# Moving the per-batch transpose of the normalised rows from TensorE and PSUM to 32x32 VectorE transposes in SBUF, with stage A's slot table shifted to match

A Trainium2 kernel in raw Bass, reviewed for correctness before it was run.

## The reference

~~~python
import numpy as np
import jax
import jax.numpy as jnp
def _softmax(x, axis=-1):
    return jax.nn.softmax(x, axis=axis)
def _gelu(x):
    return jax.nn.gelu(x, approximate=True)
def _silu(x):
    return jax.nn.silu(x)
def _sigmoid(x):
    return jax.nn.sigmoid(x)
def _layernorm(x, axis=-1, eps=1e-05):
    m = jnp.mean(x, axis=axis, keepdims=True)
    v = jnp.var(x, axis=axis, keepdims=True)
    return (x - m) / jnp.sqrt(v + eps)
def _scatter_add(tgt, idx, src, axis=0):
    return tgt.at[idx].add(src)
def _segment_sum(src, seg, n):
    return jax.ops.segment_sum(src, seg, n)
kernel_name = 'mk_cond_resid_d4_seqx_r4_4c448d'
def setup_inputs(seed: int=0):
    np.random.seed(seed)
    _w = jnp.asarray
    def _rec_inputs():
        import jax
        import jax.numpy as jnp
        _rk = jax.random.key(seed)
        x = -7.109e-05 + 0.9999 * jax.random.normal(jax.random.fold_in(_rk, 1), (4, 512, 256), jnp.float32)
        _lenS = 512 - jax.random.randint(jax.random.fold_in(_rk, 7), (4,), 0, max(1, 512 // 4) + 1, jnp.int32)
        _lenS2 = 512 - jax.random.randint(jax.random.fold_in(_rk, 8), (4,), 0, max(1, 512 // 4) + 1, jnp.int32)
        itok_B_0_8 = jax.random.randint(jax.random.fold_in(_rk, 11), (4,), 0, 9, jnp.int32)
        itok_B_0_7 = jax.random.randint(jax.random.fold_in(_rk, 12), (4,), 0, 8, jnp.int32)
        itok_B_0_2 = jax.random.randint(jax.random.fold_in(_rk, 13), (4,), 0, 3, jnp.int32)
        return (x, itok_B_0_8, itok_B_0_7, itok_B_0_2)
    x, itok_B_0_8, itok_B_0_7, itok_B_0_2 = _rec_inputs()
    def _L0_cond_setup():
        import jax, jax.numpy as jnp
        import numpy as np
        LN_EPS = 1e-05
        key = jax.random.key(seed)
        ks = jax.random.split(key, 8)
        B, S, H, A, L = (32, 512, 256, 64, 10)
        return {'hidden_states': jax.random.normal(ks[0], (B, S, H), dtype=jnp.float32), 'language_ids': jax.random.randint(ks[1], (B,), 0, L, dtype=jnp.int64), 'W1': jax.random.normal(ks[2], (L, H, A), dtype=jnp.float32) * (1.0 / np.sqrt(H)), 'b1': jnp.zeros((L, A), dtype=jnp.float32), 'W2': jax.random.normal(ks[3], (L, A, H), dtype=jnp.float32) * (1.0 / np.sqrt(A)), 'b2': jnp.zeros((L, H), dtype=jnp.float32), 'gamma': jnp.ones((L, H), dtype=jnp.float32), 'beta': jnp.zeros((L, H), dtype=jnp.float32)}
    _L0_cond_all = _L0_cond_setup()
    _L0_cond_in = {k: v for k, v in _L0_cond_all.items() if k in ('W1', 'b1', 'W2', 'b2', 'gamma', 'beta')}
    del _L0_cond_all
    def _L1_cond_setup():
        import jax, jax.numpy as jnp
        import numpy as np
        S, O, H = (8, 256, 256)
        B, N = (32, 128)
        key = jax.random.key(seed)
        k1, k2, k3, k4 = jax.random.split(key, 4)
        x = jax.random.normal(k1, (B, N, H), dtype=jnp.float32)
        subject_id = jax.random.randint(k2, (B,), 0, S)
        wbound = jnp.sqrt(2.0 / 6.0) * jnp.sqrt(3.0 / H)
        weight = jax.random.uniform(k3, (S, O, H), minval=-wbound, maxval=wbound, dtype=jnp.float32)
        bbound = 1.0 / jnp.sqrt(H)
        bias = jax.random.uniform(k4, (S, O), minval=-bbound, maxval=bbound, dtype=jnp.float32)
        return {'x': x, 'subject_id': subject_id, 'weight': weight, 'bias': bias}
    _L1_cond_all = _L1_cond_setup()
    _L1_cond_in = {k: v for k, v in _L1_cond_all.items() if k in ('weight', 'bias')}
    del _L1_cond_all
    def _L2_cond_setup():
        import jax, jax.numpy as jnp
        import numpy as np
        B, S, D, F, E = (8, 256, 256, 1024, 4)
        def _dense(x, wi, wo):
            return jax.nn.relu(x @ wi) @ wo
        key = jax.random.key(seed)
        ks = jax.random.split(key, 10)
        scale = 0.02
        return {'hidden_states': jax.random.normal(ks[0], (B, S, D), jnp.float32), 'type_idx': jax.random.randint(ks[1], (B,), 0, 3, jnp.int32), 'expert_wi': jax.random.normal(ks[2], (E, D, F), jnp.float32) * scale, 'expert_wo': jax.random.normal(ks[3], (E, F, D), jnp.float32) * scale, 'share_wi': jax.random.normal(ks[4], (3, D, F), jnp.float32) * scale, 'share_wo': jax.random.normal(ks[5], (3, F, D), jnp.float32) * scale, 'gate_vecs': jnp.array([[0.22, 0.22, 0.2, 0.2], [0.2, 0.22, 0.22, 0.2], [0.2, 0.2, 0.22, 0.22]], jnp.float32), 'gate_w1': jax.random.normal(ks[6], (4 * D, D), jnp.float32) * scale, 'gate_w2': jax.random.normal(ks[7], (D, 4), jnp.float32) * scale}
    _L2_cond_all = _L2_cond_setup()
    _L2_cond_in = {k: v for k, v in _L2_cond_all.items() if k in ('expert_wi', 'expert_wo', 'share_wi', 'share_wo', 'gate_vecs', 'gate_w1', 'gate_w2')}
    del _L2_cond_all
    def _L3_cond_setup():
        import jax, jax.numpy as jnp
        import numpy as np
        NEG_INF = -1e+30
        key = jax.random.key(seed)
        k1, k2, k3, k4, k5 = jax.random.split(key, 5)
        B, S, D, A = (16, 256, 256, 64)
        hidden = jax.random.normal(k1, (B, S, D), dtype=jnp.float32)
        W1 = jax.random.normal(k2, (D, A), dtype=jnp.float32) / np.sqrt(D)
        b1 = jax.random.normal(k3, (A,), dtype=jnp.float32) * 0.01
        v = jax.random.normal(k4, (A,), dtype=jnp.float32) / np.sqrt(A)
        prompt_type_ids = jax.random.randint(k5, (B,), 0, 3, dtype=jnp.int32)
        return {'hidden': hidden, 'W1': W1, 'b1': b1, 'v': v, 'prompt_type_ids': prompt_type_ids}
    _L3_cond_all = _L3_cond_setup()
    _L3_cond_in = {k: v for k, v in _L3_cond_all.items() if k in ('W1', 'b1', 'v')}
    del _L3_cond_all
    return {'x': x, 'itok_B_0_8': itok_B_0_8, 'itok_B_0_7': itok_B_0_7, 'itok_B_0_2': itok_B_0_2, 'L0_cond_W1': _L0_cond_in['W1'], 'L0_cond_b1': _L0_cond_in['b1'], 'L0_cond_W2': _L0_cond_in['W2'], 'L0_cond_b2': _L0_cond_in['b2'], 'L0_cond_gamma': _L0_cond_in['gamma'], 'L0_cond_beta': _L0_cond_in['beta'], 'L1_cond_weight': _L1_cond_in['weight'], 'L1_cond_bias': _L1_cond_in['bias'], 'L2_cond_expert_wi': _L2_cond_in['expert_wi'], 'L2_cond_expert_wo': _L2_cond_in['expert_wo'], 'L2_cond_share_wi': _L2_cond_in['share_wi'], 'L2_cond_share_wo': _L2_cond_in['share_wo'], 'L2_cond_gate_vecs': _L2_cond_in['gate_vecs'], 'L2_cond_gate_w1': _L2_cond_in['gate_w1'], 'L2_cond_gate_w2': _L2_cond_in['gate_w2'], 'L3_cond_W1': _L3_cond_in['W1'], 'L3_cond_b1': _L3_cond_in['b1'], 'L3_cond_v': _L3_cond_in['v']}
def reference(x, itok_B_0_8, itok_B_0_7, itok_B_0_2, L0_cond_W1, L0_cond_b1, L0_cond_W2, L0_cond_b2, L0_cond_gamma, L0_cond_beta, L1_cond_weight, L1_cond_bias, L2_cond_expert_wi, L2_cond_expert_wo, L2_cond_share_wi, L2_cond_share_wo, L2_cond_gate_vecs, L2_cond_gate_w1, L2_cond_gate_w2, L3_cond_W1, L3_cond_b1, L3_cond_v):
    import jax
    import jax.numpy as jnp
    def _L0_cond_ref(hidden_states, language_ids, W1, b1, W2, b2, gamma, beta):
        import jax, jax.numpy as jnp
        import numpy as np
        LN_EPS = 1e-05
        w1 = W1[language_ids]
        w2 = W2[language_ids]
        h = jnp.einsum('bsh,bha->bsa', hidden_states, w1) + b1[language_ids][:, None, :]
        h = jax.nn.relu(h)
        adapted = jnp.einsum('bsa,bah->bsh', h, w2) + b2[language_ids][:, None, :]
        x = hidden_states + adapted
        mean = jnp.mean(x, axis=-1, keepdims=True)
        var = jnp.mean(jnp.square(x - mean), axis=-1, keepdims=True)
        normed = (x - mean) * jax.lax.rsqrt(var + LN_EPS)
        return normed * gamma[language_ids][:, None, :] + beta[language_ids][:, None, :]
    def _L1_cond_ref(x, subject_id, weight, bias):
        import jax, jax.numpy as jnp
        import numpy as np
        S, O, H = (8, 256, 256)
        B, N = (32, 128)
        W = weight[subject_id]
        b = bias[subject_id]
        y = jnp.einsum('bnh,boh->bno', x, W) + b[:, None, :]
        return y
    def _L2_cond_ref(hidden_states, type_idx, expert_wi, expert_wo, share_wi, share_wo, gate_vecs, gate_w1, gate_w2):
        import jax, jax.numpy as jnp
        import numpy as np
        B, S, D, F, E = (8, 256, 256, 1024, 4)
        def _dense(x, wi, wo):
            return jax.nn.relu(x @ wi) @ wo
        s0 = _dense(hidden_states, share_wi[0], share_wo[0])
        s1 = _dense(hidden_states, share_wi[1], share_wo[1])
        s2 = _dense(hidden_states, share_wi[2], share_wo[2])
        idx_a = type_idx
        idx_b = type_idx + 1
        out_a = jnp.einsum('bsf,bfd->bsd', jax.nn.relu(jnp.einsum('bsd,bdf->bsf', hidden_states, expert_wi[idx_a])), expert_wo[idx_a])
        out_b = jnp.einsum('bsf,bfd->bsd', jax.nn.relu(jnp.einsum('bsd,bdf->bsf', hidden_states, expert_wi[idx_b])), expert_wo[idx_b])
        p = jax.nn.softmax(gate_vecs / 0.1, axis=-1)
        wa = p[type_idx, idx_a][:, None, None]
        wb = p[type_idx, idx_b][:, None, None]
        expert_out = out_a * wa + out_b * wb
        gi = jnp.concatenate([expert_out[:, 0], s0[:, 0], s1[:, 0], s2[:, 0]], axis=-1)
        g = jax.nn.softmax(jax.nn.relu(gi @ gate_w1) @ gate_w2, axis=-1)
        out = expert_out * g[:, 0, None, None] + s0 * g[:, 1, None, None] + s1 * g[:, 2, None, None] + s2 * g[:, 3, None, None]
        return out
    def _L3_cond_ref(hidden, W1, b1, v, prompt_type_ids):
        import jax, jax.numpy as jnp
        import numpy as np
        NEG_INF = -1e+30
        B, S, D = hidden.shape
        attn_in = jnp.tanh(jnp.einsum('bsd,da->bsa', hidden, W1) + b1)
        scores = jnp.einsum('bsa,a->bs', attn_in, v)
        idx = jnp.arange(S)
        j = idx[:, None]
        l = idx[None, :]
        prefix_m = l <= j
        postfix_m = l >= j
        cloze_m = l != j
        pt = prompt_type_ids[:, None, None]
        mask = jnp.where(pt == 0, prefix_m[None], jnp.where(pt == 1, postfix_m[None], cloze_m[None]))
        masked_scores = jnp.where(mask, scores[:, None, :], NEG_INF)
        p = jax.nn.softmax(masked_scores, axis=-1)
        cnt = jnp.sum(mask, axis=-1).astype(hidden.dtype)
        pooled = jnp.einsum('bjl,bld->bjd', p, hidden) / cnt[..., None]
        return pooled
    x = x + _L0_cond_ref(x, itok_B_0_8, L0_cond_W1, L0_cond_b1, L0_cond_W2, L0_cond_b2, L0_cond_gamma, L0_cond_beta)
    x = x + _L1_cond_ref(x, itok_B_0_7, L1_cond_weight, L1_cond_bias)
    x = x + _L2_cond_ref(x, itok_B_0_2, L2_cond_expert_wi, L2_cond_expert_wo, L2_cond_share_wi, L2_cond_share_wo, L2_cond_gate_vecs, L2_cond_gate_w1, L2_cond_gate_w2)
    x = x + _L3_cond_ref(x, L3_cond_W1, L3_cond_b1, L3_cond_v, itok_B_0_2)
    return x
_drawn_inputs = setup_inputs
def setup_inputs(seed=0):
    import zlib
    import numpy as np
    out = dict(_drawn_inputs(seed))
    spreads = {'L0_cond_b1': (0.0, 0.267),
     'L0_cond_b2': (0.0, 0.1),
     'L0_cond_gamma': (1.0, 0.2),
     'L0_cond_beta': (0.0, 0.1)}
    factors = {'L1_cond_bias': 3.563,
     'L2_cond_expert_wi': 4.949,
     'L2_cond_expert_wo': 4.105,
     'L2_cond_gate_vecs': 44.819,
     'L2_cond_gate_w1': 8.0,
     'L2_cond_gate_w2': 8.0,
     'L3_cond_W1': 13.357,
     'L3_cond_b1': 64.0,
     'L3_cond_v': 3.926}
    for name, (base, spread) in spreads.items():
        noise = np.random.default_rng([zlib.crc32(name.encode()), seed]).standard_normal(out[name].shape)
        drawn = base * np.exp(spread * noise) if base else spread * noise
        out[name] = jnp.asarray(drawn.astype(out[name].dtype))
    for name, factor in factors.items():
        out[name] = (out[name] * factor).astype(out[name].dtype)
    return out
~~~

## The kernel before

This version passed the check below.

Parts that the change does not touch are left out, as marked.

~~~python
from contextlib import ExitStack
import concourse.bass as bass
from concourse import mybir
ALU = mybir.AluOpType
ACT = mybir.ActivationFunctionType
AX = mybir.AxisListType
F32 = mybir.dt.float32
F32R = mybir.dt.float32r
BF16 = mybir.dt.bfloat16
I32 = mybir.dt.int32
P = 128
NEG = -1e30
LN_EPS = 1e-5
GATE_TEMP = 0.1
class Steps:
    def __init__(self, sem, names, first=0):
        self.sem, self.names, self.first = sem, names.split(), first
    def at(self, i, name):
        return i * len(self.names) + (self.names.index(name) + 1 - self.first * len(self.names))
def cond_resid_program(
    nc, x, lang_id, subj_id, type_id,
    L0_W1, L0_b1, L0_W2, L0_b2, L0_gamma, L0_beta,
# ... lines 23 to 25 left out
):
    B, S, D = x.shape
    KD = D // P
    R = S // P
    A = L0_W1.shape[2]
    F = L2_share_wi.shape[2]
    CH = F // P
    NETS = 2 + L2_share_wi.shape[0]
    NG = NETS - 1
    SLOTS = NETS * CH
    PAIRS = SLOTS // 2
    RING = 5
    AHEAD = 3
    HALVES = 2 * NETS
    HP = CH // 4
    NT = L2_gate_vecs.shape[0]
    NE = L2_gate_vecs.shape[1]
    assert 2 * A == P
    assert PAIRS % RING == 0 and HALVES % 2 == 0 and HP == 2
    A_SLOT = dict(w1=20, blocks=20, xT=22, w2=25, subj_blocks=25, hid=26, subj_w=27, adapt=28, stats=29, xb=31, norm=30, normT=32, x1_hi=33, x1_lo=35, y=36, base=37)
    GATE_SUM = {23: 0, 27: 1, 38: 2}
    C_SLOT = dict(gate_split=0, gate=2, gate_scores=1, logits=2, gates=3, comb=3, x3_split=7, row_blocks=8, mask=9, att=10, scores=12, prefix=13, suffix=14,
                  max=15, val=15, edge=16, exp=17, split=18, tsum=20, out=22)
    HB = 3
    LAG = HB - 1
    NET_AT = (2, 0, 1, 3, 4)
    GROUP_AT = (0, 1, 1, 2, 3)
    GROUP_FIRST = (0, CH, 3 * CH, 4 * CH)
    GROUP_END = (CH, 3 * CH, 4 * CH, 5 * CH)
    GATE_OF = (1, 0, 2, 3)
    GROUP_BANKS = ((1, 0), (2, 0), (1, 0), (2, 0))
    LATE_TSUM = SLOTS - CH
    HS = S // 2
    HALF0_END = SLOTS - CH // 2 - 1
    END_BASE, END_GATE = SLOTS // 2 + 2, HALF0_END + 2
    WARM_XT, WARM_SUBJ = 6, 3
    with ExitStack() as ctx:
        def sb(name, shape, dt=F32):
            return ctx.enter_context(nc.sbuf_tensor(name, shape, dt))
        def psum(name, shape):
            return ctx.enter_context(nc.psum_tensor(name, shape, F32))
        def sem(name):
            return ctx.enter_context(nc.semaphore(name))
        def f32(ap):
            return ap.bitcast(F32)
        ident = sb("ident", [P, P])
        ones = sb("ones", [P, P])
        ones_r = sb("ones_r", [P, P], F32R)
        rel_sign = sb("rel_sign", [P, P], BF16)
        G = 32
# ... lines 76 to 91 left out
        NPAR = 6 + R
# ... lines 93 to 105 left out
        ONE_HI, ONE_LO = A, A + G
# ... lines 107 to 164 left out
        VW = D + 2
# ... lines 166 to 187 left out
        gate_w2_rows = values_end[:, 0:NG, 0:D]
        GATE_COPIES = P.bit_length() - 1
        assert NG <= R
        wgt = sb("wgt", [P, 2, S])
        wgt_st = sb("wgt_st", [P, S], F32R)
        prob = sb("prob", [P, 2, S])
        tile_exp, products = wgt[:, 1], (prob[:, 1], norm[:, 0:2].rearrange("p r d -> p (r d)"))
        prob_hi = sb("prob_hi", [P, S], F32R)
        prob_lo = sb("prob_lo", [P, S], F32R)
        den = sb("den", [P, R])
        rden = sb("rden", [P, R])
        den_late = sb("den_late", [P, R])
        rden_late = sb("rden_late", [P, R])
        out_rows = sb("out_rows", [P, R, D])
        first_subj_wT = out_rows[:, 0:KD]
        BK = 32
        x_blocks, xT = next_x2T, x1T
        subj_blocks, subj_wT = subj_w, norm[:, 0:KD]
        row_blocks = netT[:, NG - 1].rearrange("p k s -> p (k s)")
        ps_hid = psum("ps_hid", [P, HB, S])
        ps_net = psum("ps_net", [P, 3, S])
        ps_side = psum("ps_side", [P, 2, S])
        types_in, small_in, gate_in = sem("types_in"), sem("small_in"), sem("gate_in")
        gate_row_in, gate_rows_in = sem("gate_row_in"), sem("gate_rows_in")
        x0_in = [sem("x0_in0"), sem("x0_in1")]
        blocks_in, rows_in, x_in, subj_in, subj_b_in, out_stored = sem("blocks_in"), sem("rows_in"), sem("x_in"), sem("subj_in"), sem("subj_b_in"), sem("out_stored")
        w1_in, b1_in, b2_in, w2_in, beta_in, gamma_in = sem("w1_in"), sem("b1_in"), sem("b2_in"), sem("w2_in"), sem("beta_in"), sem("gamma_in")
        raw_in = [sem("raw_in0"), sem("raw_in1")]
        zeros_ready, const_ready, const_step, rel_ready, att_w_ready = (
            sem("zeros_ready"), sem("const_ready"), sem("const_step"), sem("rel_ready"), sem("att_w_ready"))
        par_step, par_exp_done, mix_ready = sem("par_step"), sem("par_exp_done"), sem("mix_ready")
        x2_hi_ready, x2_lo_ready = sem("x2_hi_ready"), sem("x2_lo_ready")
        w_hi_ready, w_lo_ready, end_wo_lo_ready = sem("w_hi_ready"), sem("w_lo_ready"), sem("end_wo_lo_ready")
        first_wi_hi, first_wi_lo = sem("first_wi_hi"), sem("first_wi_lo")
        hid_done, hid_hi_ready, hid_lo_ready = sem("hid_done"), sem("hid_hi_ready"), sem("hid_lo_ready")
        net_chunk_done = sem("net_chunk_done")
        base_ready = sem("base_ready")
        end_row_ready = sem("end_row_ready")
        evac_act = Steps(sem("evac_act"), "g0 g1 g2 g3")
        evac_dve = Steps(sem("evac_dve"), "g0 g1 g2 g3")
        a_pe = Steps(sem("a_pe"), "hid adapt0 adapt1 normT0 normT1 y0 y1", 1)
        a_act = Steps(sem("a_act"), "xhi0 xhi1 hid_below hid_up subj_w_hi x1hi0 x1hi1", 1)
        a_dve = Steps(sem("a_dve"), "w1_hi xT0 xT1 xlo0 xlo1 w2_hi w2_up b2_hi b2_lo subj_wT hid_sum hid_hi hid_lo subj_w_lo sum0 sum1 stats sums mean var_eps "
                                    "norm xb0 xb1 x1T0 x1T1 x1lo0 x1lo1 x2T0 x2T1", 1)
        a_pool = Steps(sem("a_pool"), "w1_lo w2_lo rstd", 1)
        p_pe = Steps(sem("p_pe"), "xT0 xT1 hid0 adapt0 adapt1 hid1 adapt2 adapt3 subj_wT normT0 normT1 y0 y1")
        p_act = Steps(sem("p_act"), "xT0 xT1 hid0 xb0 hid1 xb1 norm0 subj_wT norm1")
        p_dve = Steps(sem("p_dve"), "stats0 sum1 stats1 aggr0 var_eps0 stats2 norm0 sum3 stats3 aggr1 var_eps1 x1T00 x1T01 norm1 x1T10 x1T11")
        p_pool = Steps(sem("p_pool"), "rstd0 shift0 rstd1 shift1")
        gate_sum = Steps(sem("gate_added"), "g0k0 g0k1 g1k0 g1k1 g2k0 g2k1 g3k0 g3k1")
        c_pe = Steps(sem("c_pe"), "gate_row att score_row tsum out0 out1 out2 out3")
        c_act = Steps(sem("c_act"), "gate_exp x3hi0 x3hi1 att_below att tile_exp wgt exp tsum_hi")
        c_dve = Steps(sem("c_dve"), "gate_hi gate_lo gate_scores gate_max gate_rec gates comb00 comb10 comb01 comb11 comb02 comb12 comb03 comb13 x3lo0 x3lo1 row_blocks mask "
                                    "att_sum att_hi att_lo diag score_col prefix max1 suffix tops top neg_top sel own bias max2 val_hi val_lo arg sums sum_columns den_hi den_lo "
                                    "wgt_hi phi plo wgt_lo tsum_lo den0 rden0 out0 out1 den1 rden1 out2 out3")
        e_pe = Steps(sem("e_pe"), "gate_h logits att0 att1 score_row0 score_row1 rows0 rows1 score_col tsum out0 out1 out2 out3")
        e_act = Steps(sem("e_act"), "last0 gate_h gate_exp gated0 gated1 att0 att1 rows0 rows1 score_col edge wgt0 wgt_hi0 exp0 tsum wgt1 wgt_hi1 exp1 late2 late3")
        e_dve = Steps(sem("e_dve"), "mask gate_max gate_rec gates comb0 comb1 comb2 comb3 mid last10 last11 ones prefix0 prefix1 suffix "
                                    "tops top below sel max10 own max20 bias arg0 max11 max21 arg1 late_den0 late_rden0 late_den1 late_rden1 tsum_lo "
                                    "late0 late1 den0 den1 rden0 out0 out1 den2 den3 rden1 out2 out3")
        e_pool = Steps(sem("e_pool"), "comb0 comb1 wgt_lo0 wgt_lo1 late2 late3")
        block = ctx.enter_context(nc.Block())
        def c_steps(i, final):
# ... lines 251 to 277 left out
        LATE = B - 2
# ... lines 279 to 302 left out
        def _(sp):
            lang_row, subj_row, type_row = (a.rearrange("(o b) -> o b", o=1) for a in (lang_id, subj_id, type_id))
            def load_blocks(dst, src, sem):
                for k in range(KD):
                    for a in range(P // BK):
                        cols, part = slice(k * P + a * BK, k * P + (a + 1) * BK), slice(a * BK, (a + 1) * BK)
                        sp.dma_start(dst[part, k].rearrange("p (c e) -> p c e", e=BK),
                                     src[:, :, cols].rearrange("o (c j) e -> j (o c) e", j=BK)).then_inc(sem, 16)
            def place_rows(i):
                sp.wait_ge(c_dve.sem, c_dve.at(i, "row_blocks"))
# ... lines 313 to 320 left out
            def load_params(i):
                lang = sp.value_load(lang_row[0:1, bass.ds(i, 1)], min_val=0, max_val=L0_W1.shape[0] - 1)
                la = bass.ds(lang, 1)
                with nc.allow_non_contiguous_dma(reason="a few vectors, one element to a partition"):
                    sp.dma_start(w1[:], L0_W1[la].rearrange("o (k p) a -> p (o k) a", p=P)).then_inc(w1_in, 16)
                    sp.dma_start(b1[:], L0_b1[la].rearrange("o a -> a o")).then_inc(b1_in, 16)
                    sp.dma_start(b2[ONE_HI:ONE_HI + 1], L0_b2[la]).then_inc(b2_in, 16)
                    sp.dma_start(w2[:], L0_W2[la].rearrange("o a d -> (o a) d")).then_inc(w2_in, 16)
                    sp.dma_start(beta[:], L0_beta[la].rearrange("o (k p) -> p (o k)", p=P)).then_inc(beta_in, 16)
                    sp.dma_start(gamma[:], L0_gamma[la].rearrange("o (k p) -> p (o k)", p=P)).then_inc(gamma_in, 16)
            def load_subject(i):
                subj = sp.value_load(subj_row[0:1, bass.ds(i, 1)], min_val=0, max_val=L1_weight.shape[0] - 1)
# ... lines 333 to 412 left out
        def _(pe):
# ... lines 414 to 453 left out
            def stage_a(slot, i, after_c):
                if slot == A_SLOT["hid"]:
# ... lines 456 to 459 left out
                    pe.wait_ge(a_pool.sem, a_pool.at(i, "w1_lo"))
                    product_both(ps_side[:, 0], w1_st, (a_dve.sem, a_dve.at(i, "xlo1"))).then_inc(a_pe.sem, 1)
                if slot == A_SLOT["adapt"]:
                    for t in range(2):
# ... lines 464 to 467 left out
                        else:
                            pe.wait_ge(a_dve.sem, a_dve.at(i, "subj_w_lo"))
                        adapt_half(ps_side[:, t], t).then_inc(a_pe.sem, 1)
                if 0 <= slot - A_SLOT["y"] < KD:
                    o = slot - A_SLOT["y"]
                    pe.wait_ge(a_act.sem, a_act.at(i, "x1hi0"))
                    product(ps_side[:, o], [(subj_wT_hi[:, k, o * P:(o + 1) * P], subj_wT_lo[:, k, o * P:(o + 1) * P],
                                             opT_hi[:, k], opT_lo[:, k]) for k in range(KD)],
                            (a_dve.sem, a_dve.at(i, "x1lo1")), (a_act.sem, a_act.at(i, "x1hi1"))).then_inc(a_pe.sem, 1)
            def prologue():
                warm = ps_hid[:, 2]
# ... lines 479 to 500 left out
            def adapter_hidden(h):
                pe.wait_ge(p_act.sem, p_act.at(0, f"xT{h}"))
                if h == 0:
                    pe.wait_ge(w1_in, 16)
# ... lines 505 to 507 left out
            def adapted_rows(r):
                if r % 2 == 0:
                    if r == 2:
                        pe.wait_ge(p_act.sem, p_act.at(0, "hid0"))
                    mm(adapted_bank(r), ident[:], x_rows[:, r], start=True, stop=False)
                    pe.wait_ge(p_act.sem, p_act.at(0, f"hid{r // 2}"))
                    if r == 0:
                        pe.wait_ge(zeros_ready, 3)
# ... lines 516 to 518 left out
            def normalised_rows(h):
                pe.wait_ge(p_act.sem, p_act.at(0, f"xb{h}"))
                pe.wait_ge(p_dve.sem, p_dve.at(0, f"norm{h}"))
                pe.wait_ge(p_act.sem, p_act.at(0, f"norm{h}"))
                transpose_half(ps_side[:, h], norm, h).then_inc(p_pe.sem, 1)
            def x2_part(h, o):
                for k in range(KD):
                    if o == 0:
                        pe.wait_ge(p_dve.sem, p_dve.at(0, f"x1T{h}{k}"))
                    last = mm(ps_net[:, h, o * HS:(o + 1) * HS], first_subj_wT[:, k, o * P:(o + 1) * P], x1T[:, k, rows_half(h)],
                              start=(o == 0 and k == 0), stop=(k == KD - 1), skip_group_check=True)
# ... lines 530 to 554 left out
                return last
            def transpose_rows(t, bank):
                for r in (2 * t, 2 * t + 1):
                    for k in range(KD):
                        c = (r % 2) * D + k * P
                        last = nc.tensor.transpose(bank[:, c:c + P], x3T[:, k, r * P:(r + 1) * P], ident[:])
                return last
            def stage_c(slot, i):
                if slot == C_SLOT["gate"]:
                    pe.wait_ge(a_dve.sem, a_dve.at(i + 1, "x2T0"))
                    pe.wait_ge(att_w_ready, 1)
                    pe.wait_ge(c_dve.sem, c_dve.at(i, "gate_lo"))
                    gate_row().then_inc(c_pe.sem, 1)
                if slot == C_SLOT["att"]:
                    pe.wait_ge(att_w_ready, 2)
                    pe.wait_ge(c_act.sem, c_act.at(i, "x3hi1"))
                    product_both(ps_side[:, 0], att_w_st, (c_dve.sem, c_dve.at(i, "x3lo1"))).then_inc(c_pe.sem, 1)
                attention(slot, i, False)
            def normalised(slot, i):
                if 0 <= slot - A_SLOT["normT"] < KD:
                    k = slot - A_SLOT["normT"]
                    pe.wait_ge(a_dve.sem, a_dve.at(i, "norm"))
                    for r in range(R):
                        last = nc.tensor.transpose(ps_side[:, k, r * P:(r + 1) * P], norm[:, r, k * P:(k + 1) * P], ident[:])
                    last.then_inc(a_pe.sem, 1)
            def score_row(slot, i):
                if slot == C_SLOT["scores"]:
                    row = score_banks(False)[0]
                    pe.wait_ge(c_dve.sem, c_dve.at(i, "att_lo"))
                    mm(row, att_v_lo[:], att_split[:], start=True, stop=False)
                    mm(row, att_v_hi[:], att_split[:], start=False, stop=True).then_inc(c_pe.sem, 1)
            def attention(slot, i, final):
                if slot == (LATE_TSUM if i == LATE else C_SLOT["tsum"]):
                    tile_sums(i)
                if 0 <= slot - C_SLOT["out"] < 2 and i != LATE:
                    t = 2 * (slot - C_SLOT["out"])
                    pooled((t, t + 1), i, "loop")
            def tile_sums(i):
                pe.wait_ge(c_dve.sem, c_dve.at(i, "sum_columns"))
                for k in range(KD):
                    last = nc.tensor.transpose(tsum_bank(False)[:, k * P:(k + 1) * P], sum_columns[:, k], ident[:])
                last.then_inc(c_pe.sem, 1)
            def pooled(tiles, i, mode):
# ... lines 598 to 682 left out
            def second_product_halved(b, q):
                net, tiles, c = NG - 1, chunks(q, True), q % (CH // 2)
                w, half = tiles[0][0] % RING, int(q > HALF0_END)
                if c == 0:
                    bank_free(b, net, half)
                def term(wo, hid, n, k, start=False, stop=False):
                    return mm(ps_net[:, GROUP_BANKS[net][half], k * HS:(k + 1) * HS], wo[:, w, n, k * P:(k + 1) * P], hid[:, ring(b, q), tiles[n][3]],
                              start=start, stop=stop, skip_group_check=True)
# ... lines 691 to 702 left out
            def second_product(b, q, first, halved):
# ... lines 704 to 709 left out
                for k in range(KD):
                    if opens:
                        bank_free(b, net, k)
                    cols, dst = slice(k * P, (k + 1) * P), ps_net[:, GROUP_BANKS[net][k]]
                    mm(dst, wo_hi[:, w, q % 2, cols], hid_hi[:, slot], start=opens, stop=False)
                    mm(dst, wo_lo[:, w, q % 2, cols], hid_hi[:, slot], start=False, stop=False)
                pe.wait_ge(hid_lo_ready, b * SLOTS + q + 1)
                for k in range(KD):
                    cols, dst = slice(k * P, (k + 1) * P), ps_net[:, GROUP_BANKS[net][k]]
                    last = mm(dst, wo_hi[:, w, q % 2, cols], hid_lo[:, slot], start=False, stop=closes)
                last.then_inc(net_chunk_done, 1)
            def batch(b, first, last):
                for q in range(SLOTS):
                    first_product(b, q, first, last)
                    if not first and (not last or q < C_SLOT["out"] or q == LATE_TSUM):
                        stage_c(q, b - 1)
                    if not last:
                        stage_a(q, b + 1, not first)
                    if last and q == END_GATE:
                        last_gates(q)
                    for s in second_slots(q, last):
                        second_product(b, s, first, last)
                    if not last:
                        normalised(q, b + 1)
                    if not first:
                        score_row(q, b - 1)
                    if last and q == END_GATE:
                        last_gates(q + 1)
                if last:
                    second_product(b, SLOTS - 1, first, last)
            prologue()
            batch(0, True, False)
            for b in range(1, B - 1):
                batch(b, False, False)
            batch(B - 1, False, True)
            last_attention()
        @block.scalar
        def _(act):
            fn = nc.scalar.activation
            def stage_a(slot, i, after_c):
                if 0 <= slot - A_SLOT["xT"] < KD:
                    k = slot - A_SLOT["xT"]
                    act.wait_ge(a_dve.sem, a_dve.at(i, f"xT{k}"))
                    if after_c:
                        act.wait_ge(c_pe.sem, c_pe.at(i - 2, "att"))
                    fn(opT_hi[:, k], xT[:, k], ACT.Copy).then_inc(a_act.sem, 1)
                if slot == A_SLOT["hid"]:
                    act.wait_ge(a_pe.sem, a_pe.at(i, "hid"))
                    fn(hT[0:A], ps_side[A:P, 0], ACT.Copy).then_inc(a_act.sem, 1)
                if slot == A_SLOT["hid"] + 1:
                    act.wait_ge(a_dve.sem, a_dve.at(i, "hid_hi"))
                    fn(hT_both[0:A], f32(hT_hi[0:A]), ACT.Copy).then_inc(a_act.sem, 1)
                if slot == A_SLOT["subj_w"]:
                    act.wait_ge(a_dve.sem, a_dve.at(i, "subj_wT"))
                    fn(subj_wT_hi[:], subj_wT, ACT.Copy).then_inc(a_act.sem, 1)
                if 0 <= slot - A_SLOT["x1_hi"] < KD:
                    k = slot - A_SLOT["x1_hi"]
                    act.wait_ge(a_dve.sem, a_dve.at(i, f"x1T{k}"))
                    fn(opT_hi[:, k], x1T[:, k], ACT.Copy).then_inc(a_act.sem, 1)
            def stage_c(slot, i):
                if slot == C_SLOT["logits"]:
# ... lines 771 to 839 left out
            def late_out():
                act.wait_ge(e_dve.sem, e_dve.at(0, "late_rden1"))
                for t in (2, 3):
                    fn(norm[:, t], out_bank(t, "late")[:, 0:D], ACT.Copy, scale=rden_late[:, t:t + 1]).then_inc(e_act.sem, 1)
            def last_probabilities():
                def weights(h):
# ... lines 846 to 878 left out
            def split_x2(b):
                for k in range(KD):
                    act.wait_ge(a_dve.sem, a_dve.at(b, f"x2T{k}"))
                    fn(x2T_hi[:, k], next_x2T[:, k], ACT.Copy).then_inc(x2_hi_ready, 1)
            def evacuate(b, net):
                act.wait_ge(net_chunk_done, b * SLOTS + GROUP_END[net])
# ... lines 885 to 926 left out
            for h in range(2):
                act.wait_ge(p_pe.sem, p_pe.at(0, f"xT{h}"))
                fn(x1T[:, :, rows_half(h)], halves(ps_side[:, h]), ACT.Copy).then_inc(p_act.sem, 1)
            def adapter_hidden(h):
                act.wait_ge(p_pe.sem, p_pe.at(0, f"hid{h}"))
                fn(hT[0:A, rows_half(h)], ps_hid[0:A, h, 0:HS], ACT.Relu, bias=b1[:]).then_inc(p_act.sem, 1)
            def x_beta(h):
# ... lines 934 to 936 left out
            def normalise(h):
                act.wait_ge(p_pool.sem, p_pool.at(0, f"shift{h}"))
                r = 2 * h
                fn(norm[:, r], adapted_bank(r), ACT.Identity, bias=neg_shift[:, r:r + 1], scale=rstd[:, r:r + 1]).then_inc(p_act.sem, 1)
            def first_wi(p):
                last = fn(wi_hi[:, p], raw_wi[:, 0, :, 2 * p * P:2 * (p + 1) * P], ACT.Copy)
# ... lines 943 to 947 left out
            adapter_hidden(0)
            act.dma_start(subj_w[:], L1_weight[bass.ds(subj, 1)].rearrange("o (k p) d -> p (o k) d", p=P)).then_inc(subj_in, 16)
            net, cols = NET_AT[0] - 2, slice(0, F // 2)
            act.dma_start(raw_wi[:, 0], L2_share_wi[net:net + 1, :, cols].rearrange("o (k p) f -> p (o k) f", p=P)).then_inc(raw_in[0], 16)
            act.dma_start(raw_wo[:, 0], L2_share_wo[net:net + 1, cols].rearrange("o (c p) d -> p (o c) d", p=P)).then_inc(raw_in[0], 16)
            act.wait_ge(beta_in, 16)
            x_beta(0)
# ... lines 955 to 981 left out
        def _(dve):
            v = nc.vector
            def stage_a(slot, i):
                def here(name):
                    dve.wait_ge(a_dve.sem, a_dve.at(i, name))
                if slot == A_SLOT["w1"]:
                    dve.wait_ge(w1_in, 16 * (i + 1))
                    v.tensor_copy(side_by_side(w1_st)[0], w1[:]).then_inc(a_dve.sem, 1)
                if 0 <= slot - A_SLOT["blocks"] < KD:
                    k = slot - A_SLOT["blocks"]
                    dve.wait_ge(blocks_in, 16 * (P // BK) * KD * i)
                    v.transpose(xT[:, k], x_blocks[:, k]).then_inc(a_dve.sem, 1)
                if 0 <= slot - A_SLOT["xT"] < KD:
                    k = slot - A_SLOT["xT"]
                    dve.wait_ge(a_act.sem, a_act.at(i, f"xhi{k}"))
                    v.tensor_tensor(opT_lo[:, k], xT[:, k], f32(opT_hi[:, k]), ALU.subtract).then_inc(a_dve.sem, 1)
                if slot == A_SLOT["w2"]:
                    dve.wait_ge(w2_in, 16 * (i + 1))
                    v.tensor_copy(w2_hi[0:A], w2[:]).then_inc(a_dve.sem, 1)
                    v.tensor_copy(w2_hi[A:P], w2[:]).then_inc(a_dve.sem, 1)
                    dve.wait_ge(b2_in, 16 * (i + 1))
                    set_bias_row(v, dve, here, lambda ins: ins.then_inc(a_dve.sem, 1))
                if slot == A_SLOT["subj_blocks"]:
                    dve.wait_ge(subj_in, 16 + 16 * (P // BK) * KD * i)
                    for k in range(KD):
                        last = v.transpose(subj_wT[:, k], subj_blocks[:, k])
                    last.then_inc(a_dve.sem, 1)
                if slot == A_SLOT["hid"]:
                    dve.wait_ge(a_act.sem, a_act.at(i, "hid_below"))
                    dve.wait_ge(b1_in, 16 * (i + 1))
                    v.scalar_tensor_tensor(out=hT[0:A], in0=ps_side[0:A, 0], scalar=b1[:], in1=hT[0:A],
                                           op0=ALU.add, op1=ALU.add).then_inc(a_dve.sem, 1)
                    here("hid_sum")
                    v.tensor_scalar(hT_hi[0:A], hT[0:A], 0.0, None, ALU.max).then_inc(a_dve.sem, 1)
                    here("hid_hi")
                    v.scalar_tensor_tensor(out=hT_both[A:P], in0=hT[0:A], scalar=0.0, in1=f32(hT_hi[0:A]),
                                           op0=ALU.max, op1=ALU.subtract).then_inc(a_dve.sem, 1)
                if slot == A_SLOT["subj_w"]:
                    dve.wait_ge(a_act.sem, a_act.at(i, "subj_w_hi"))
                    v.tensor_tensor(subj_wT_lo[:], subj_wT, f32(subj_wT_hi[:]), ALU.subtract).then_inc(a_dve.sem, 1)
                if slot == A_SLOT["adapt"]:
                    dve.wait_ge(x_in, 16 * i)
                    for t in range(2):
                        dve.wait_ge(a_pe.sem, a_pe.at(i, f"adapt{t}"))
                        rows = slice(2 * t, 2 * t + 2)
                        v.tensor_tensor(norm[:, rows].rearrange("p r d -> p (r d)"), ps_side[:, t],
                                        x_rows[:, rows].rearrange("p r d -> p (r d)"), ALU.add).then_inc(a_dve.sem, 1)
                if slot == A_SLOT["stats"]:
                    here("sum1")
                    norm_steps(slice(0, R), here, lambda ins: ins.then_inc(a_dve.sem, 1))
                if slot == A_SLOT["xb"]:
                    dve.wait_ge(beta_in, 16 * (i + 1))
                    dve.wait_ge(gamma_in, 16 * (i + 1))
                    for k in range(KD):
                        v.tensor_scalar(xbT[:, k], xT[:, k], beta[:, k:k + 1], None, ALU.add).then_inc(a_dve.sem, 1)
                if slot == A_SLOT["norm"]:
                    dve.wait_ge(a_pool.sem, a_pool.at(i, "rstd"))
                    for r in range(R):
                        last = v.tensor_scalar(norm[:, r], norm[:, r], mean[:, r:r + 1], rstd[:, r:r + 1], ALU.subtract, ALU.mult)
                    last.then_inc(a_dve.sem, 1)
                if 0 <= slot - A_SLOT["normT"] < KD:
                    k = slot - A_SLOT["normT"]
                    dve.wait_ge(a_pe.sem, a_pe.at(i, f"normT{k}"))
                    here(f"xb{k}")
                    v.scalar_tensor_tensor(out=x1T[:, k], in0=ps_side[:, k], scalar=gamma[:, k:k + 1], in1=xbT[:, k],
                                           op0=ALU.mult, op1=ALU.add).then_inc(a_dve.sem, 1)
                if slot == A_SLOT["x1_lo"]:
                    here("x1T1")
                    for k in range(KD):
                        dve.wait_ge(a_act.sem, a_act.at(i, f"x1hi{k}"))
                        v.tensor_tensor(opT_lo[:, k], x1T[:, k], f32(opT_hi[:, k]), ALU.subtract).then_inc(a_dve.sem, 1)
                if 0 <= slot - A_SLOT["y"] < KD:
                    k = slot - A_SLOT["y"]
                    dve.wait_ge(a_pe.sem, a_pe.at(i, f"y{k}"))
                    if k == 0:
                        dve.wait_ge(subj_b_in, 16 * (i + 1))
                    v.scalar_tensor_tensor(out=next_x2T[:, k], in0=ps_side[:, k], scalar=subj_b[:, k:k + 1], in1=x1T[:, k],
                                           op0=ALU.add, op1=ALU.add).then_inc(a_dve.sem, 1)
            def make_mask(i, final):
                _, _, dve_s, n = c_steps(i, final)
                v.scalar_tensor_tensor(out=shut[:], in0=tile_sign[:], scalar=par_of(i)[:, 2:3], in1=own_tile[:], op0=ALU.is_equal, op1=ALU.max)
                v.tensor_scalar(mask[:], rel_sign[:], par_of(i)[:, 2:3], NEG, ALU.is_equal, ALU.mult).then_inc(dve_s.sem, 1)
            def gate_chain(part, i, final):
                pe_s, act_s, dve_s, n = c_steps(i, final)
                if part == 1:
                    if final:
                        dve.wait_ge(e_pe.sem, e_pe.at(0, "logits"))
                    else:
                        dve.wait_ge(c_dve.sem, c_dve.at(i, "gate_scores"))
                    v.tensor_reduce(neg_gmax[:], ps_side[:, 1, 0:NG] if final else gate_logits[:], AX.X, ALU.max, negate=True).then_inc(dve_s.sem, 1)
                if part == 2:
                    dve.wait_ge(act_s.sem, act_s.at(n, "gate_exp"))
                    v.reciprocal(gate_rec[:], gate_den[:]).then_inc(dve_s.sem, 1)
                    dve.wait_ge(dve_s.sem, dve_s.at(n, "gate_rec"))
                    v.tensor_scalar(gates[:], gate_e[:], gate_rec[:, 0:1], None, ALU.mult).then_inc(dve_s.sem, 1)
                    dve.wait_ge(dve_s.sem, dve_s.at(n, "gates"))
                    dve.wait_ge(base_ready, i + 1)
# ... lines 1079 to 1112 left out
            def stage_c(slot, i):
# ... lines 1114 to 1155 left out
                if slot == C_SLOT["val"]:
                    dve.wait_ge(rows_in, 16 * (P // BK) ** 2 * (i + 1))
                    v.tensor_copy(val_hi[:, :, 0:D], x3_rows[:]).then_inc(c_dve.sem, 1)
                    here("val_hi")
# ... lines 1160 to 1228 left out
            def attention(slot, i, final):
# ... lines 1230 to 1237 left out
                if slot == C_SLOT["scores"]:
                    dve.wait_ge(c_pe.sem, c_pe.at(i, "score_row"))
                    diag = prob[:, 0].rearrange("p (t j) -> p t j", j=P)
                    v.tensor_tensor(diag, row.rearrange("p (t j) -> p t j", j=P),
                                    ident[:].rearrange("p (o j) -> p o j", o=1).to_broadcast([P, R, P]), ALU.mult).then_inc(c_dve.sem, 1)
                    here("diag")
                    v.tensor_reduce(score_col[:], diag, AX.X, ALU.add).then_inc(c_dve.sem, 1)
# ... lines 1245 to 1422 left out
            def prologue():
# ... lines 1424 to 1429 left out
                def statistics(r):
                    dve.wait_ge(p_pe.sem, p_pe.at(0, f"adapt{r}"))
                    rows = adapted_bank(r)
                    if r % 2:
# ... lines 1434 to 1450 left out
                def add_norm(h):
                    dve.wait_ge(p_pe.sem, p_pe.at(0, f"normT{h}"))
                    for k in range(KD):
                        done(v.scalar_tensor_tensor(out=x1T[:, k, rows_half(h)], in0=halves(ps_side[:, h])[:, k], scalar=gamma[:, k:k + 1],
# ... lines 1455 to 1476 left out
            def split_x2(b):
                for k in range(KD):
                    dve.wait_ge(x2_hi_ready, KD * b + k + 1)
                    v.tensor_tensor(x2T_lo[:, k], next_x2T[:, k], f32(x2T_hi[:, k]), ALU.subtract).then_inc(x2_lo_ready, 1)
            def evacuate(b, net):
                dve.wait_ge(net_chunk_done, b * SLOTS + GROUP_END[net])
# ... lines 1483 to 1550 left out
        def _(pool):
            g = nc.gpsimd
            def stage_a(slot, i):
                if slot == A_SLOT["w1"] + 1:
                    pool.wait_ge(a_dve.sem, a_dve.at(i, "w1_hi"))
                    g.tensor_tensor(side_by_side(w1_st)[1], w1[:], f32(side_by_side(w1_st)[0]), ALU.subtract).then_inc(a_pool.sem, 1)
                if slot == A_SLOT["w2"]:
                    pool.wait_ge(a_dve.sem, a_dve.at(i, "w2_hi"))
                    g.tensor_tensor(w2_lo[0:A], w2[:], f32(w2_hi[0:A]), ALU.subtract).then_inc(a_pool.sem, 1)
                if slot == A_SLOT["stats"]:
                    pool.wait_ge(a_dve.sem, a_dve.at(i, "var_eps"))
                    g.tensor_tensor(rstd[:], var_eps[:], half_pow[:], ALU.pow).then_inc(a_pool.sem, 1)
            def last_rows():
# ... lines 1564 to 1576 left out
                for t in (2, 3):
                    pool.wait_ge(e_act.sem, e_act.at(0, f"late{t}"))
                    g.tensor_tensor(norm[:, t], norm[:, t], x3_rows[:, t], ALU.add).then_inc(e_pool.sem, 1)
            def split_weights(b, p):
                w, half = p % RING, p // HP
# ... lines 1582 to 1589 left out
            def batch(b, first, last):
                for q in range(SLOTS):
# ... lines 1592 to 1598 left out
                    if q == (END_BASE if last else A_SLOT["base"]):
# ... lines 1600 to 1602 left out
                        g.tensor_tensor(x3T[:], f32(x2T_hi[:]), f32(x2T_lo[:]), ALU.add).then_inc(base_ready, 1)
            g.memset(ident[:], 0.0).then_inc(const_ready, 1)
            pool.wait_ge(const_ready, 1)
            g.affine_select(out=ident[:], in_=ident[:], compare_op=ALU.not_equal, fill=1.0, base=0,
                            pattern=[[-1, P]], channel_multiplier=1).then_inc(const_ready, 1)
            g.memset(half_pow[:], -0.5)
            g.iota(jcol_i[:], pattern=[[P, R]], base=0, channel_multiplier=1).then_inc(const_ready, 1)
            pool.wait_ge(const_ready, 3)
            for h in range(2):
# ... lines 1612 to 1631 left out
            g.iota(tile_i[:], pattern=[[1, R]], base=0, channel_multiplier=-1)
            g.iota(prob[:, 0, 0:P].bitcast(I32), pattern=[[1, P]], base=0, channel_multiplier=-1).then_inc(const_ready, 1)
            g.tensor_tensor(tile_row[:], ident[:, 0:R], ident[:, G:G + R], ALU.add).then_inc(const_ready, 1)
            pool.wait_ge(const_ready, 5)
            g.tensor_tensor(tile_row[:], tile_row[:], ident[:, 2 * G:2 * G + R], ALU.add)
# ... lines 1637 to 1643 left out
_INS = ["x", "itok_B_0_8", "itok_B_0_7", "itok_B_0_2",
# ... lines 1645 to 1649 left out
def kernel(**inputs):
# ... lines 1651 to 1656 left out
    for name in _INS:
        a = _np.ascontiguousarray(inputs[name])
        arrays[f"in_{name}_dram"] = a
        args.append(nc.dram_tensor(f"in_{name}_dram", a.shape, _mybir.dt.from_np(a.dtype), kind="ExternalInput").ap())
    shape = inputs["x"].shape
    args.append(nc.dram_tensor("out_0_dram", shape, _mybir.dt.float32, kind="ExternalOutput").ap())
# ... lines 1663 to 1666 left out
~~~

## The change

Stage A prepares the next batch while the current one runs. It used to turn the normalised rows with TensorE transposes into `ps_side`. The change does that with sixteen VectorE block transposes from `norm` into `normT`, which reuses `next_x2T`, so TensorE loses eight transposes per batch. The chain from `w2` to `norm` moves one slot earlier to make room for the two `turn` slots. `x1T` is then formed from SBUF in one slot.

~~~diff
--- before.py
+++ after.py
@@ -41,9 +41,9 @@
     NT = L2_gate_vecs.shape[0]
     NE = L2_gate_vecs.shape[1]
     assert 2 * A == P
     assert PAIRS % RING == 0 and HALVES % 2 == 0 and HP == 2
-    A_SLOT = dict(w1=20, blocks=20, xT=22, w2=25, subj_blocks=25, hid=26, subj_w=27, adapt=28, stats=29, xb=31, norm=30, normT=32, x1_hi=33, x1_lo=35, y=36, base=37)
+    A_SLOT = dict(w1=20, blocks=20, xT=22, w2=24, subj_blocks=24, hid=25, subj_w=26, adapt=27, stats=28, xb=32, norm=29, turn=30, x1=32, x1_hi=33, x1_lo=35, y=36, base=37)
     GATE_SUM = {23: 0, 27: 1, 38: 2}
     C_SLOT = dict(gate_split=0, gate=2, gate_scores=1, logits=2, gates=3, comb=3, x3_split=7, row_blocks=8, mask=9, att=10, scores=12, prefix=13, suffix=14,
                   max=15, val=15, edge=16, exp=17, split=18, tsum=20, out=22)
     HB = 3
@@ -202,8 +202,9 @@
         first_subj_wT = out_rows[:, 0:KD]
         BK = 32
         x_blocks, xT = next_x2T, x1T
         subj_blocks, subj_wT = subj_w, norm[:, 0:KD]
+        normT = next_x2T
         row_blocks = netT[:, NG - 1].rearrange("p k s -> p (k s)")
         ps_hid = psum("ps_hid", [P, HB, S])
         ps_net = psum("ps_net", [P, 3, S])
         ps_side = psum("ps_side", [P, 2, S])
@@ -224,12 +225,12 @@
         base_ready = sem("base_ready")
         end_row_ready = sem("end_row_ready")
         evac_act = Steps(sem("evac_act"), "g0 g1 g2 g3")
         evac_dve = Steps(sem("evac_dve"), "g0 g1 g2 g3")
-        a_pe = Steps(sem("a_pe"), "hid adapt0 adapt1 normT0 normT1 y0 y1", 1)
+        a_pe = Steps(sem("a_pe"), "hid adapt0 adapt1 y0 y1", 1)
         a_act = Steps(sem("a_act"), "xhi0 xhi1 hid_below hid_up subj_w_hi x1hi0 x1hi1", 1)
         a_dve = Steps(sem("a_dve"), "w1_hi xT0 xT1 xlo0 xlo1 w2_hi w2_up b2_hi b2_lo subj_wT hid_sum hid_hi hid_lo subj_w_lo sum0 sum1 stats sums mean var_eps "
-                                    "norm xb0 xb1 x1T0 x1T1 x1lo0 x1lo1 x2T0 x2T1", 1)
+                                    "norm turn0 turn1 xb0 xb1 x1T0 x1T1 x1lo0 x1lo1 x2T0 x2T1", 1)
         a_pool = Steps(sem("a_pool"), "w1_lo w2_lo rstd", 1)
         p_pe = Steps(sem("p_pe"), "xT0 xT1 hid0 adapt0 adapt1 hid1 adapt2 adapt3 subj_wT normT0 normT1 y0 y1")
         p_act = Steps(sem("p_act"), "xT0 xT1 hid0 xb0 hid1 xb1 norm0 subj_wT norm1")
         p_dve = Steps(sem("p_dve"), "stats0 sum1 stats1 aggr0 var_eps0 stats2 norm0 sum3 stats3 aggr1 var_eps1 x1T00 x1T01 norm1 x1T10 x1T11")
@@ -569,15 +570,8 @@
                     pe.wait_ge(att_w_ready, 2)
                     pe.wait_ge(c_act.sem, c_act.at(i, "x3hi1"))
                     product_both(ps_side[:, 0], att_w_st, (c_dve.sem, c_dve.at(i, "x3lo1"))).then_inc(c_pe.sem, 1)
                 attention(slot, i, False)
-            def normalised(slot, i):
-                if 0 <= slot - A_SLOT["normT"] < KD:
-                    k = slot - A_SLOT["normT"]
-                    pe.wait_ge(a_dve.sem, a_dve.at(i, "norm"))
-                    for r in range(R):
-                        last = nc.tensor.transpose(ps_side[:, k, r * P:(r + 1) * P], norm[:, r, k * P:(k + 1) * P], ident[:])
-                    last.then_inc(a_pe.sem, 1)
             def score_row(slot, i):
                 if slot == C_SLOT["scores"]:
                     row = score_banks(False)[0]
                     pe.wait_ge(c_dve.sem, c_dve.at(i, "att_lo"))
@@ -728,10 +722,8 @@
                     if last and q == END_GATE:
                         last_gates(q)
                     for s in second_slots(q, last):
                         second_product(b, s, first, last)
-                    if not last:
-                        normalised(q, b + 1)
                     if not first:
                         score_row(q, b - 1)
                     if last and q == END_GATE:
                         last_gates(q + 1)
@@ -1020,8 +1012,9 @@
                     dve.wait_ge(a_act.sem, a_act.at(i, "subj_w_hi"))
                     v.tensor_tensor(subj_wT_lo[:], subj_wT, f32(subj_wT_hi[:]), ALU.subtract).then_inc(a_dve.sem, 1)
                 if slot == A_SLOT["adapt"]:
                     dve.wait_ge(x_in, 16 * i)
+                    here("subj_w_lo")
                     for t in range(2):
                         dve.wait_ge(a_pe.sem, a_pe.at(i, f"adapt{t}"))
                         rows = slice(2 * t, 2 * t + 2)
                         v.tensor_tensor(norm[:, rows].rearrange("p r d -> p (r d)"), ps_side[:, t],
@@ -1033,19 +1026,25 @@
                     dve.wait_ge(beta_in, 16 * (i + 1))
                     dve.wait_ge(gamma_in, 16 * (i + 1))
                     for k in range(KD):
                         v.tensor_scalar(xbT[:, k], xT[:, k], beta[:, k:k + 1], None, ALU.add).then_inc(a_dve.sem, 1)
+                if slot == A_SLOT["x1"]:
+                    here("turn1")
+                    for k in range(KD):
+                        here(f"xb{k}")
+                        v.scalar_tensor_tensor(out=x1T[:, k], in0=normT[:, k], scalar=gamma[:, k:k + 1], in1=xbT[:, k],
+                                               op0=ALU.mult, op1=ALU.add).then_inc(a_dve.sem, 1)
                 if slot == A_SLOT["norm"]:
                     dve.wait_ge(a_pool.sem, a_pool.at(i, "rstd"))
                     for r in range(R):
                         last = v.tensor_scalar(norm[:, r], norm[:, r], mean[:, r:r + 1], rstd[:, r:r + 1], ALU.subtract, ALU.mult)
                     last.then_inc(a_dve.sem, 1)
-                if 0 <= slot - A_SLOT["normT"] < KD:
-                    k = slot - A_SLOT["normT"]
-                    dve.wait_ge(a_pe.sem, a_pe.at(i, f"normT{k}"))
-                    here(f"xb{k}")
-                    v.scalar_tensor_tensor(out=x1T[:, k], in0=ps_side[:, k], scalar=gamma[:, k:k + 1], in1=xbT[:, k],
-                                           op0=ALU.mult, op1=ALU.add).then_inc(a_dve.sem, 1)
+                if 0 <= slot - A_SLOT["turn"] < 2:
+                    h = slot - A_SLOT["turn"]
+                    here("norm")
+                    for a in (2 * h, 2 * h + 1):
+                        last = turn_rows(a)
+                    last.then_inc(a_dve.sem, 1)
                 if slot == A_SLOT["x1_lo"]:
                     here("x1T1")
                     for k in range(KD):
                         dve.wait_ge(a_act.sem, a_act.at(i, f"x1hi{k}"))
@@ -1056,8 +1055,14 @@
                     if k == 0:
                         dve.wait_ge(subj_b_in, 16 * (i + 1))
                     v.scalar_tensor_tensor(out=next_x2T[:, k], in0=ps_side[:, k], scalar=subj_b[:, k:k + 1], in1=x1T[:, k],
                                            op0=ALU.add, op1=ALU.add).then_inc(a_dve.sem, 1)
+            def turn_rows(a):
+                for c in range(P // BK):
+                    rows = norm[a * BK:(a + 1) * BK].rearrange("p r (k d) -> p k r d", d=P)[:, :, :, c * BK:(c + 1) * BK]
+                    cols = normT[c * BK:(c + 1) * BK].rearrange("p k (r s) -> p k r s", s=P)[:, :, :, a * BK:(a + 1) * BK]
+                    last = v.transpose(cols, rows)
+                return last
             def make_mask(i, final):
                 _, _, dve_s, n = c_steps(i, final)
                 v.scalar_tensor_tensor(out=shut[:], in0=tile_sign[:], scalar=par_of(i)[:, 2:3], in1=own_tile[:], op0=ALU.is_equal, op1=ALU.max)
                 v.tensor_scalar(mask[:], rel_sign[:], par_of(i)[:, 2:3], NEG, ALU.is_equal, ALU.mult).then_inc(dve_s.sem, 1)
~~~

## The check

The check is the build for the chip, then a run in the instruction-level simulator with its race detector on. The run must end, and the outputs must be finite and agree with the reference within bounds. The ways it can end:

A. it passes
B. a data race: two accesses to the same memory (SBUF, PSUM or DRAM) that nothing orders, a PSUM bank conflict among them
C. a semaphore race: a wait that different increments can meet, or an increment or clear that is not ordered with a wait and can change what the wait sees
D. deadlock or hang: instructions wait on each other for ever, whether the build finds the cycle, the simulator stops, or the run times out
E. NaN or inf turns up in an output or on the way
F. wrong values: finite, but they differ from the reference by more than the check allows
G. a read of memory that was never written or still holds another tile's data, or an access out of bounds
H. the build refuses the kernel: no space, an operand or instruction that the hardware rules do not allow, or a check of the builder such as low-precision accumulation
I. the chip stops the program with an error

## The review, before the run

**Buffer reuse, the main risk.** `normT = next_x2T`, which is also `x_blocks`. Its life for batch i has four stages.
- SP loads the blocks, and VectorE waits on `blocks_in` and turns them at slots 20 and 21.
- `turn` writes at slots 30 and 31, behind `here("norm")`. That count covers `xT0` and `xT1`, so the block reads are over.
- `x1` reads at slot 32, behind `here("turn1")`.
- `y` overwrites at slots 36 and 37, behind `a_pe` `y{k}`. TensorE reaches that only after `x1lo1`, which follows `x1T1`.

The ACT and VectorE reads in `split_x2` fall after `x2T` and before the next block load. None of those lines moved.

**`x1T` and `xT`.** They are one buffer. `xb` reads `xT` and then `x1` overwrites it. Both sit in slot 32 with the `xb` block first in the code, and `here(f"xb{k}")` orders each half. The definition of `xbT` is not shown. If it shared `next_x2T`, `xb` would destroy `normT`.

**`norm`.** `subj_wT` is `norm[:, 0:KD]`. ACT reads it before `subj_w_hi` and VectorE reads it for `subj_w_lo`. The sums overwrite it only after the new `here("subj_w_lo")`. The later readers of `norm` are now on VectorE itself.

**Transpose indices.** `rows` has shape [32, 2, 4, 32] and element [j, k, r, p] = norm[32a+j, r, 128k+32c+p]. `cols` has the same shape and element [p, k, r, j] = normT[32c+p, k, 128r+32a+j]. Swapping each 32x32 block gives normT[d, k, s] = row s, feature 128k+d, as wanted. Over a, c in 0..3 all 128 x 2 x 512 elements are written, so nothing is read unwritten. The Trainium skill's VectorE page says this engine transposes independent 32x32 blocks, which is why sixteen calls move block (a, c) to (c, a). Start partitions are multiples of 32 and the dtype is fp32, as in the existing transposes. What is new is three free dimensions and a source and destination in different quadrants. There is one tensor input, so the two-input quadrant hang does not apply.

**Semaphore order.** `a_dve` now has 31 names. The increments per batch are 1+2+2+4+1+3+1+2+4+1+2+2+2+2+2 = 31. Program order by slot matches:
- slot 24: `w2` then `subj_blocks`
- slots 25 to 29: `hid`, `subj_w`, `adapt`, `stats`, `norm`
- slots 30 and 31: `turn`
- slot 32: `xb` then `x1`
- slots 35 to 37: `x1_lo` and `y`

`a_pe` has five names and five increments. `a_act` keeps `hid_up` before `subj_w_hi` in slot 26. The Pool order is `w1_lo` at 21, `w2_lo` at 24 and `rstd` at 28.

**PSUM.** With the transposes gone, `ps_side` goes from the sums straight to `y`. The `y` product waits on `x1hi0`, which follows `x1T0`, and that is after both sums read the banks. `opT_lo` is rewritten at slot 35. VectorE has by then waited on `adapt`, which follows `hid` in `a_pe`, so TensorE's reads are finished.

**Deadlock.**
- TensorE `hid` at 25 needs `xlo1` (slot 23) and `w1_lo` (slot 21).
- `adapt` at 27 needs VectorE events up to 26.
- VectorE `norm` at 29 needs `rstd` from Pool slot 28. That may follow the Pool's weight split, which needs second products through slot 25, issued in TensorE slot 27. No path returns to VectorE slot 29.
- The attention output finishes its TensorE part at slot 23, still ahead of `hid` at 25. The wait that protects `ps_side[:, 0]` there is in unshown lines, and only the slot moved.

**Names.** The shown uses of `a_pe` `normT` and `A_SLOT["normT"]` are all removed. `p_pe` keeps its own `normT0` and `normT1`.

**Numerics.** The block transpose moves fp32 unchanged, and the multiply-add is the same.

The least trusted place is `v.transpose(cols, rows)` with its four-dimensional patterns, followed by an unseen alias of `next_x2T`.

A 0.80, B 0.05, C 0.01, D 0.03, E 0.01, F 0.05, G 0.01, H 0.04, I 0.00

Forecast: A

## The result

The version passed the check. It also gave the right result on a Trainium2 chip.

## An earlier try

An earlier version of this change failed with a data race:

~~~text
RaceCondition: Single-core race (core 0)
WRITE(norm) without proper synchronization with prior op READ(norm) which is DVE instruction #130, but this WRITE is only synchronized with DVE instructions through #127.
Prior Instruction I-5131 : DVE TensorTensor wait:S[a_act]>=5 out=[dt.float32r@subj_wT_lo_set:[[512, 128], [1, 512]]] in=[dt.float32@norm_set:[[1024, 128], [1, 512]], dt.float32@subj_wT_hi_set:[[512, 128], [1, 512]]] op=AluOpType.subtract  update:S[a_dve]++1
Current Instruction I-5136 : DVE TensorTensor wait:S[a_pe]>=2 out=[dt.float32@norm_set:[[1024, 128], [1, 512]]] in=[dt.float32@ps_side_set:[[1024, 128], [1, 512]], dt.float32@x_rows_set:[[1024, 128], [1, 512]]] op=AluOpType.add  update:S[a_dve]++1
~~~

From that version to this one:

~~~diff
--- before.py
+++ after.py
@@ -1007,18 +1007,19 @@
                     v.tensor_scalar(hT_hi[0:A], hT[0:A], 0.0, None, ALU.max).then_inc(a_dve.sem, 1)
                     here("hid_hi")
                     v.scalar_tensor_tensor(out=hT_both[A:P], in0=hT[0:A], scalar=0.0, in1=f32(hT_hi[0:A]),
                                            op0=ALU.max, op1=ALU.subtract).then_inc(a_dve.sem, 1)
                 if slot == A_SLOT["subj_w"]:
                     dve.wait_ge(a_act.sem, a_act.at(i, "subj_w_hi"))
                     v.tensor_tensor(subj_wT_lo[:], subj_wT, f32(subj_wT_hi[:]), ALU.subtract).then_inc(a_dve.sem, 1)
                 if slot == A_SLOT["adapt"]:
                     dve.wait_ge(x_in, 16 * i)
+                    here("subj_w_lo")
                     for t in range(2):
                         dve.wait_ge(a_pe.sem, a_pe.at(i, f"adapt{t}"))
                         rows = slice(2 * t, 2 * t + 2)
                         v.tensor_tensor(norm[:, rows].rearrange("p r d -> p (r d)"), ps_side[:, t],
                                         x_rows[:, rows].rearrange("p r d -> p (r d)"), ALU.add).then_inc(a_dve.sem, 1)
                 if slot == A_SLOT["stats"]:
                     here("sum1")
                     norm_steps(slice(0, R), here, lambda ins: ins.then_inc(a_dve.sem, 1))
                 if slot == A_SLOT["xb"]:
~~~

## Which parts matter

Each of these was run through the same check:

- the change without its part at lines 573 to 579 (from `def normalised(slot, i):`) of the kernel before: passed the check

## Why

**`norm` under two names.** This is the place the runs decide. `subj_wT` is `norm[:, 0:KD]`, and VectorE reads it in the `subj_w` block to make `subj_wT_lo`. The `adapt` block then writes `norm[:, 0:2]`, which are the same 512 elements per partition.

Both instructions are on VectorE, yet program order was not enough for the check. The earlier try lacked only `here("subj_w_lo")` and failed as a race between this TensorTensor read and the add into `norm`. The reported waits fit i = 1: `a_pe.at(1, "adapt0")` is 5 + 2 - 5 = 2, and `a_act.at(1, "subj_w_hi")` is 7 + 5 - 7 = 5. So the racing write is `sum0`, t = 0.

The waits in force at that write, the one on `adapt0` included, proved VectorE finished only through #127, and the read is #130. The added line waits for `a_dve` >= 14 at i = 1, which is the increment of the read itself.

The kernel before passed without the line, with these steps at slots 27 and 28. Which wait ordered them then, and which part of the shift of slots lost it, is not settled by the evidence.

**`normT`, `x_blocks` and `next_x2T`.** These are one buffer.
- The block reads end at `xT1`, and `here("norm")` stands at a later count.
- `turn` writes in slots 30 and 31, and `x1` reads in slot 32 behind `here("turn1")`.
- `y` overwrites only after TensorE's `y{k}`. That product waits on `x1lo1` and `x1hi1`, both of which come after `x1T1`.

Each `turn` step increments only on its last transpose. The detector accepted that, as it does for `norm`.

**Name order in `a_dve`.** There are 31 names and 31 increments per batch, and the order of names must be the order of issue. `xb` sits at 32, after both turns, and its block precedes the `x1` block in the code. Had `xb` stayed at 31, its block would run before the `turn` block of that slot. At i = 1 the increments would be `turn0` 22nd, `xb0` 23rd, `xb1` 24th and `turn1` 25th. The first `x1` instruction waits for 23 and 24, so it would read `normT[:, 0]` before the second turn was known to be done (not run).

**`x1T` over `xT`.** `xb{k}` reads `xT[:, k]` before `x1` overwrites it, behind `here(f"xb{k}")`.

**Transpose indices.** The Trainium skill's page on VectorE says that its transpose works on separate 32x32 blocks. `turn_rows` therefore moves block (a, c) of each tile to (c, a) through its slices. Over a and c in 0..3 every element of `normT` is written once. Keeping `a` and `c` in their old places would have left the tiles only half turned, with wrong values (not run). The passing values confirm the layout.

**PSUM.** The transposes into `ps_side` are gone. The `y` product waits on `x1hi0`, whose chain comes after both sums have read the banks.

**The part left out.** Keeping the definition of `normalised` also passed. It increments nothing unless called, and its call was removed separately. That run shows only that this deletion is tidying. It says nothing about keeping the call, which would look up the missing `A_SLOT["normT"]` (not run).

## On a chip

This version also gave the right result on a Trainium2 chip, which covers the fp32 transposes that read one 32-partition group and write another. The Trainium skill's VectorE page reports measured stale reads on that engine where no semaphore stood between a write and the next read. For the write after a read that the earlier try got wrong, nothing shown says what a chip would do.

## The review in hindsight

The forecast was right. The step that decided it is "The sums overwrite it only after the new `here("subj_w_lo")`", since that line is the whole difference between the race and the pass. The review found the alias `subj_wT` = `norm[:, 0:KD]` and tied the wait to it.

It did not say why a wait is needed between two instructions of the same engine, nor that the wait on `adapt0` does not cover the read. Working that out would have shown that the pass rests on this line. The review instead put its least trust in the patterns of `v.transpose(cols, rows)`, which held. Its index arithmetic and its count of 31 increments against 31 names were sound, and the run bears them out.

## What to carry to other kernels

When steps move between slots of a hand-synchronised schedule, recheck every pair of accesses to one buffer on the same engine, a write after a read included: program order did not satisfy the check here. For each pair off TensorE, find the wait or explicit drain that covers the earlier instruction itself, and resolve aliases such as `subj_wT` and `norm` first. About earlier work on the waiting engine itself, a wait on another engine proves no more than what that engine had waited for, directly or through others; in the earlier try the waits reached #127 when #130 was needed.
